# A change to a kernel

A Trainium2 kernel in raw Bass. Each change is traced through the code before it is run; then its result is given, and at the end why.

## The inputs

The reference program's inputs, by name, type and shape:

~~~text
x: float32 [8, 128, 256]
ctx_2048: float32 [8, 128, 256]
mask_BxS2_bk0: bool [8, 128]
g_xattn: float32 [2]
g_ffn: float32 [2]
L0_ffn_gate_w: float32 [256, 8]
L0_ffn_gate_b: float32 [8]
L0_ffn_w1: float32 [8, 256, 1024]
L0_ffn_b1: float32 [8, 1024]
L0_ffn_w2: float32 [8, 1024, 256]
L0_ffn_b2: float32 [8, 256]
L1_ffn_gate_w: float32 [64, 256]
L1_ffn_experts_w1: float32 [64, 176, 256]
L1_ffn_experts_w2: float32 [64, 256, 176]
L1_ffn_shared_gate_up: float32 [704, 256]
L1_ffn_shared_down: float32 [256, 352]
~~~

## The kernel

This version passes the check below. Parts that the changes do not touch are left out, as marked.

~~~python
import concourse.bass as bass
from concourse import mybir
from contextlib import ExitStack
F32 = mybir.dt.float32
F32R = mybir.dt.float32r
U8 = mybir.dt.uint8
ALU = mybir.AluOpType
ACT = mybir.ActivationFunctionType
AX_X = mybir.AxisListType.X
P = 128
B, S, D = 8, 128, 256
KD = D // P
TOK = B * S
HALF = TOK // 2
PAIRS = B // 2
E0, F0, TOP0 = 8, 1024, 2
E1, I1, TOP1, SH1 = 64, 176, 6, 352
EPS = 1e-5
NEG = -1e30
ROUNDS = 8
CH0 = F0 // P
EPR0 = E0 // ROUNDS
EPR1 = E1 // ROUNDS
CH1 = EPR1 * I1 // P
SHC = -(-SH1 // P)
SLOTS = CH1
CSLOTS = 4
SPAN0 = CH0 // 2
UNIT = (2, 2, 1, 1)
GROUPS_BEFORE = tuple(sum(B // u for u in UNIT[:n]) for n in range(4))
AHEAD = 3
COMB_AT = 3
STEPS0, STEPSH, STEPS1 = 2 * CH0 * ROUNDS, 2 * SHC, 2 * CH1 * ROUNDS
BASE_SH = STEPS0
BASE1 = STEPS0 + STEPSH
LAST = STEPS0 + STEPSH + STEPS1
WB_SH = CH0 * ROUNDS
WB1 = WB_SH + 2 * SHC
CREDIT = 2
def loads_before(layer, slot):
    if layer == 0:
        return 0
    return (ROUNDS if slot < CH0 else 0) + (1 if slot < 2 * SHC else 0)
def pieces(t):
    found, row = [], t * P
    while row < (t + 1) * P:
        expert = row // I1
        end = min((expert + 1) * I1, (t + 1) * P)
        found.append((expert, row - t * P, end - t * P))
        row = end
    return found
def spread_loads(slot, chunks):
    return sum(len(pieces(t)) for t in range(chunks) if t % CSLOTS == slot)
def flamingo_kernel(nc, x, ctx, ctx_t, mask, g_xattn, g_ffn, gate0, gate0_b, w0, b1, b2,
                    gate1, w1, w_shared, out):
    comb_rows = nc.dram_tensor("comb_rows", (2, E1, TOK), F32).ap()
    with ExitStack() as stack:
        def sb(name, shape, dt=F32):
            return stack.enter_context(nc.sbuf_tensor(name, shape, dt))
        def sem(name):
            return stack.enter_context(nc.semaphore(name))
        xs = sb("xs", [P, B, D])
        xn = sb("xn", [P, B, D])
        xn_t = sb("xn_t", [P, KD, TOK])
# ... lines 65 to 69 left out
        ident = sb("ident", [P, P])
# ... lines 71 to 83 left out
        gate_b_sb = sb("gate_b_sb", [E0, 1])
# ... lines 85 to 104 left out
        comb = sb("comb", [P, B, E1])
        comb_t = sb("comb_t", [E1, TOK])
        logit_t = comb_t[0:E0, :]
        comb_b = sb("comb_b", [P, CSLOTS, TOK])
# ... lines 109 to 111 left out
        ps_h = [stack.enter_context(nc.psum_tensor(f"ps_h{i}", [P, HALF], F32)) for i in range(2)]
        ps_a = [stack.enter_context(nc.psum_tensor(f"ps_a{i}", [P, HALF], F32)) for i in range(2)]
        ps_o = [stack.enter_context(nc.psum_tensor(f"ps_o{i}", [P, HALF], F32)) for i in range(4)]
        ps_r = [ps_o[2], ps_o[3], ps_h[0], ps_h[1], ps_a[0], ps_a[1], ps_o[2], ps_o[3]]
        ps_t = ps_h + ps_a
        def shared_banks(s):
            return ps_a if s == 1 else ps_h
        x_in = [sem(f"x_in{q}") for q in range(PAIRS)]
# ... lines 120 to 122 left out
        vec = sem("vec")
        gains_ready, moments_ready, rstd_ready, scale_ready, xn_ready = (
            sem(n) for n in ("gains_ready", "moments_ready", "rstd_ready", "scale_ready", "xn_ready"))
        xn_turned, xn_t_ready, xt_hi_ready = (sem(n) for n in ("xn_turned", "xn_t_ready", "xt_hi_ready"))
        xt_lo_ready = [sem("xt_lo_dve_ready"), sem("xt_lo_pool_ready")]
        score0_ready, max_ready, probs_ready, probs_turned, probs_t_ready, read0_ready = (
            sem(n) for n in ("score0_ready", "max_ready", "probs_ready", "probs_turned", "probs_t_ready", "read0_ready"))
        score1_done, score1_ready, read1_ready = (sem(n) for n in ("score1_done", "score1_ready", "read1_ready"))
        logits_done, shifted_ready, expo_ready, comb_ready, comb_turned, comb_t_ready, comb_out = (
            sem(n) for n in ("logits_done", "shifted_ready", "expo_ready", "comb_ready", "comb_turned", "comb_t_ready", "comb_out"))
# ... lines 133 to 135 left out
        up_done, linear_done, act_done, mult_done, hi_done, lo_done, down_done = (
            sem(n) for n in ("up_done", "linear_done", "act_done", "mult_done", "hi_done", "lo_done", "down_done"))
# ... lines 138 to 140 left out
        gated, logit_t_ready = sem("gated"), sem("logit_t_ready")
        first_turned, first_spread_dve, first_spread_act = (
            sem(n) for n in ("first_turned", "first_spread_dve", "first_spread_act"))
        block = stack.enter_context(nc.Block())
        @block.sync
        def _(sp):
            for q in range(PAIRS):
                sp.dma_start(xs[:, 2 * q:2 * q + 2, :], x[2 * q:2 * q + 2].rearrange("b s d -> s b d")).then_inc(x_in[q], 16)
            for q in range(PAIRS):
                sp.dma_start(ctx_tsb[:, 2 * q:2 * q + 2], ctx_t[:, 2 * q:2 * q + 2]).then_inc(ctx_t_in[q], 16)
            sp.dma_start(ctx_sb[:], ctx.rearrange("b s d -> s b d")).then_inc(ctx_in, 16)
            for dst, src in ((gate_sb[0][:], gate0), (gate_sb[1][:], gate1), (gate_b_sb[:], gate0_b.unsqueeze(1)),
                             (b1_sb[:], b1), (b2_sb[:], b2)):
                sp.dma_start(dst, src).then_inc(small_in, 16)
            def load_weights(block, t, split_no):
                if split_no is not None:
                    sp.wait_ge(w_split, split_no)
                sp.dma_start(stage[:, t, :], block).then_inc(w_in[t], 16)
            def spread0(i, part, steps_done):
                if steps_done is not None:
                    sp.wait_ge(mult_done, steps_done)
                sp.dma_start(comb_b[:, part, :], comb_rows[0, i].partition_broadcast(P)).then_inc(comb_in[part], 16)
            def spread1(i, t, steps_done):
                if steps_done is not None:
                    sp.wait_ge(mult_done, steps_done)
                for expert, first, end in pieces(t):
                    sp.dma_start(comb_b[first:end, t % CSLOTS, :],
                                 comb_rows1[i, expert].partition_broadcast(end - first)).then_inc(comb_in[t % CSLOTS], 16)
            def round0(i, first, last):
                for t in range(CH0):
                    if t % SPAN0 == 0 and not (first and t == 0):
                        spread0(i, t // SPAN0, None if first else
                                (i - 1) * (2 * CH0) + (2 * (t + SPAN0) + CREDIT))
                    if not last:
                        load_weights(w0_v[i + 1, t], t, i * CH0 + (t + 1))
                    elif t < 2 * SHC:
                        load_weights(w_shared[t], t, i * CH0 + (t + 1))
                    else:
                        load_weights(w1_v[0, t], t, i * CH0 + (t + 1))
            def round1(i, first, last):
                for t in range(CH1):
                    if t >= CSLOTS:
                        free = i * (2 * CH1) + (BASE1 + 2 * (t - CSLOTS + 1) + CREDIT)
                    elif first:
                        free = STEPS0 + CREDIT
                    else:
                        before = max(u for u in range(CH1) if u % CSLOTS == t)
                        free = (i - 1) * (2 * CH1) + (BASE1 + 2 * (before + 1) + CREDIT)
                    spread1(i, t, free)
                    if not last:
                        load_weights(w1_v[i + 1, t], t, i * CH1 + (WB1 + t + 1))
            w0_v = w0.rearrange("(i t) p n -> i t p n", t=CH0)
            w1_v = w1.rearrange("(i t) p n -> i t p n", t=CH1)
            comb_rows1 = comb_rows[1].rearrange("(i e) t -> i e t", e=EPR1)
            for t in range(CH0):
                load_weights(w0_v[0, t], t, None)
            for t in range(CH0, CH1):
                load_weights(w1_v[0, t], t, None)
            sp.wait_ge(comb_out, 16)
            round0(0, True, False)
            with sp.Fori(1, ROUNDS - 1) as i:
                round0(i, False, False)
            round0(ROUNDS - 1, False, True)
            for t in range(2 * SHC):
                load_weights(w1_v[0, t], t, WB_SH + t + 1)
            sp.wait_ge(comb_out, 32)
            round1(0, True, False)
            with sp.Fori(1, ROUNDS - 1) as i:
                round1(i, False, False)
            round1(ROUNDS - 1, False, True)
            for q in range(PAIRS):
                sp.wait_ge(out_ready, q + 1)
                sp.dma_start(out[2 * q:2 * q + 2].rearrange("b s d -> s b d"), xs[:, 2 * q:2 * q + 2, :]).then_inc(stored, 16)
            sp.wait_ge(stored, 16 * PAIRS)
        @block.gpsimd
        def _(pool):
            pool.memset(zero[:], 0.0).then_inc(const_ready, 1)
            pool.memset(ident[:], 0.0).then_inc(const_ready, 1)
            pool.memset(minus_half[:], -0.5).then_inc(const_ready, 1)
            pool.wait_ge(const_ready, 3)
# ... lines 221 to 234 left out
            def after_step(step):
                return step + 1 + CREDIT
            def lower_norm(n, q):
                pool.wait_ge(xt_hi_ready, PAIRS * n + q + 1)
                cols = slice(q * 2 * S, (q + 1) * 2 * S)
                pool.tensor_tensor(xt_lo[:, :, cols], xn_t[:, :, cols], xt_hi[:, :, cols].bitcast(F32),
                                   ALU.subtract).then_inc(xt_lo_ready[1], 1)
# ... lines 242 to 282 left out
        def _(pe):
            def turn_norm(n, q):
                for b in (2 * q, 2 * q + 1):
                    pe.wait_ge(xn_ready, (0, 1, 3)[n] * B + b + 1)
                    for k in range(KD):
                        m = nc.tensor.transpose(ps_t[q][:, k * 2 * S + (b % 2) * S:k * 2 * S + (b % 2 + 1) * S],
                                                xn[:, b, k * P:(k + 1) * P], ident[:])
                m.then_inc(xn_turned, 1)
            def three(dst, w, w_cols, moving, m_cols, start, stop):
                (hi_w, lo_w), (hi_m, lo_m) = w, moving
                nc.tensor.matmul(dst, w_cols(hi_w), m_cols(hi_m), start=start, stop=False)
                nc.tensor.matmul(dst, w_cols(hi_w), m_cols(lo_m), start=False, stop=False)
                return nc.tensor.matmul(dst, w_cols(lo_w), m_cols(hi_m), start=False, stop=stop)
            def up(dst, t, half, first_col):
                for k in range(KD):
                    m = three(dst, (w_hi, w_lo), lambda w: w[:, t, first_col + k * P:first_col + (k + 1) * P],
                              (xt_hi, xt_lo), lambda v: v[:, k, half * HALF:(half + 1) * HALF], k == 0, k == KD - 1)
                return m
            def down(t, half, start, stop):
                for d in range(KD):
                    m = three(ps_o[2 * d + half][:], (w_hi, w_lo), lambda w: w[:, t, D + d * P:D + (d + 1) * P],
                              (hid_hi, hid_lo), lambda v: v[:, half, :], start, stop)
                m.then_inc(down_done, 1)
            def up_step(half, t, step, block_no):
                if half == 0:
                    pe.wait_ge(w_split, block_no + 1)
                pe.wait_ge(act_done, step + 1)
                up(ps_h[half][:], t, half, 0).then_inc(up_done, 1)
            def round_steps(layer, i, last, begun=0):
                chunks = CH0 if layer == 0 else CH1
                base = 0 if layer == 0 else BASE1
                wbase = 0 if layer == 0 else WB1
                steps = 2 * chunks
                for s in range(steps):
                    ahead = s + 2
                    wrap = ahead >= steps
                    t, half = (ahead % steps) // 2, s % 2
                    if s >= begun and not (last and wrap):
                        up_step(half, t, i * steps + (base + ahead), i * chunks + (wbase + ahead // 2))
                    pe.wait_ge(lo_done, i * steps + (base + s + 1 + CREDIT))
                    down(s // 2, half, begun > 0 and s < 2, last and s >= steps - 2)
            def rounds(layer, first):
                with pe.Fori(first, ROUNDS - 1) as i:
                    round_steps(layer, i, False)
                round_steps(layer, ROUNDS - 1, True)
            def gate0_pair(q):
                pe.wait_ge(xn_t_ready, PAIRS + q + 1)
                for k in range(KD):
                    m = nc.tensor.matmul(ps_o[q // 2][0:E0, (q % 2) * 2 * S:(q % 2 + 1) * 2 * S], gate_sb[0][:, k, :],
                                         xn_t[:, k, q * 2 * S:(q + 1) * 2 * S], start=(k == 0), stop=(k == KD - 1))
                if q % 2:
                    m.then_inc(gated, 1)
            def turn_logits():
                pe.wait_ge(logit_t_ready, 2)
                for b in range(B):
                    m = nc.tensor.transpose(ps_o[2][:, b * E0:(b + 1) * E0], logit_t[:, b * S:(b + 1) * S],
                                            ident[0:E0, 0:E0])
                m.then_inc(logits_done, 1)
            def gate1_pair(q):
                pe.wait_ge(xn_t_ready, PAIRS * 2 + q + 1)
                for b in (2 * q, 2 * q + 1):
                    for k in range(KD):
                        m = nc.tensor.matmul(ps_o[0][:, b * E1:(b + 1) * E1], xn_t[:, k, b * S:(b + 1) * S],
                                             gate_sb[1][:, k, :], start=(k == 0), stop=(k == KD - 1))
                if q == PAIRS - 1:
                    m.then_inc(logits_done, 1)
            def score0(q):
                pe.wait_ge(ctx_t_in[q], 16)
                pe.wait_ge(xn_t_ready, q + 1)
                for b in (2 * q, 2 * q + 1):
                    for k in range(KD):
                        m = nc.tensor.matmul(ps_o[b // 4][:, (b % 4) * S:(b % 4 + 1) * S], xn_t[:, k, b * S:(b + 1) * S],
                                             ctx_tsb[:, b, k, :], start=(k == 0), stop=(k == KD - 1))
                if q % 2:
                    m.then_inc(score0_ready, 1)
            def turn_comb(layer, banks):
                experts = (E0, E1)[layer]
                pe.wait_ge(comb_ready, layer + 1)
                for b in range(B):
                    m = nc.tensor.transpose(banks[b // 4][0:experts, (b % 4) * S:(b % 4 + 1) * S],
                                            comb[:, b, 0:experts], ident[:])
                m.then_inc(comb_turned, 1)
# ... lines 365 to 393 left out
            for g in range(2):
# ... lines 395 to 401 left out
                for b in range(4 * g, 4 * g + 4):
                    nc.tensor.matmul(ps_t[b // 2][:, (b % 2) * D:(b % 2 + 1) * D], probs_t[:, b, :], ctx_sb[:, b, :],
                                     start=True, stop=True).then_inc(read0_ready, 1)
            pe.wait_ge(small_in, 16 * 5)
            turn_norm(1, 0)
            for q in range(1, PAIRS):
                turn_norm(1, q)
                gate0_pair(q - 1)
            gate0_pair(PAIRS - 1)
            for half in range(2):
                pe.wait_ge(xt_lo_ready[half], 2)
                up_step(half, 0, half, 0)
                if half == 0:
                    turn_logits()
            up_step(0, 1, 2, 1)
            pe.wait_ge(comb_ready, 1)
            for g in range(2):
                for b in range(4 * g, 4 * g + 4):
                    m = nc.tensor.matmul(ps_o[2 * g][:, (b % 4) * S:(b % 4 + 1) * S],
                                         comb[:, b, 0:1].broadcast_to([P, P]), ident[:], start=True, stop=True)
                m.then_inc(first_turned, 1)
                if g == 0:
                    turn_comb(0, (ps_o[1], ps_o[3]))
            up_step(1, 1, 3, 1)
            pe.wait_ge(first_spread_dve, 1)
            pe.wait_ge(first_spread_act, 1)
            pe.wait_ge(comb_t_ready, 2)
            round_steps(0, 0, False, begun=2)
            for d in range(KD):
# ... lines 431 to 446 left out
            for q in range(PAIRS):
                pe.wait_ge(xn_ready, 3 * B + q + 3)
                turn_norm(2, q)
                if q > 0:
                    gate1_pair(q - 1)
            gate1_pair(PAIRS - 1)
            for s in range(STEPSH):
                if s < 2:
                    pe.wait_ge(xt_lo_ready[s], 4)
# ... lines 456 to 458 left out
                if s >= 2:
                    pe.wait_ge(act_done, BASE_SH + before + 1 + CREDIT)
                up(shared_banks(s)[0][:], s // 2, s % 2, 0).then_inc(up_done, 1)
                if s % 2 == 0:
                    pe.wait_ge(w_split, WB_SH + SHC + s // 2 + 1)
                if s >= 2:
                    pe.wait_ge(mult_done, BASE_SH + before + 1 + CREDIT)
                up(shared_banks(s)[1][:], SHC + s // 2, s % 2, 0).then_inc(linear_done, 1)
                if s >= 1:
                    pe.wait_ge(lo_done, BASE_SH + s + CREDIT)
                    if s == 1:
                        pe.wait_ge(shifted_ready, 2)
                    down((s - 1) // 2, (s - 1) % 2, s < 3, False)
                if s == COMB_AT:
                    turn_comb(1, ps_a)
            pe.wait_ge(act_done, BASE1 + CREDIT)
            up_step(0, 0, BASE1, WB1)
            pe.wait_ge(mult_done, BASE1 + CREDIT)
# ... lines 477 to 482 left out
        def _(act):
            def norm(n, q):
                act.wait_ge(scale_ready, GROUPS_BEFORE[n] + q + 1)
                for b in range(UNIT[n] * q, UNIT[n] * (q + 1)):
                    nc.scalar.activation(xn[:, b, :], xs[:, b, :], ACT.Identity, bias=shift_n[:, b:b + 1],
                                         scale=rstd[:, b:b + 1]).then_inc(xn_ready, 1)
            def take_turned(n, q):
                act.wait_ge(xn_turned, PAIRS * n + q + 1)
                nc.scalar.activation(xn_t[:, :, q * 2 * S:(q + 1) * 2 * S],
                                     ps_t[q][:].rearrange("p (k t) -> p k t", k=KD), ACT.Copy).then_inc(xn_t_ready, 1)
            def upper_norm(n, q):
                act.wait_ge(xn_t_ready, PAIRS * n + q + 1)
                nc.scalar.activation(xt_hi[:, :, q * 2 * S:(q + 1) * 2 * S],
                                     xn_t[:, :, q * 2 * S:(q + 1) * 2 * S], ACT.Copy).then_inc(xt_hi_ready, 1)
            def exponent(layer):
                act.wait_ge(shifted_ready, layer + 1)
                n = B * (E0, E1)[layer]
                nc.scalar.activation(expo[:, 0:n], logit[:, 0:n], ACT.Exp).then_inc(expo_ready, 1)
            def take_comb(layer, banks):
                experts = (E0, E1)[layer]
                act.wait_ge(comb_turned, layer + 1)
                for g in range(2):
                    nc.scalar.activation(comb_t[0:experts, g * HALF:(g + 1) * HALF], banks[g][0:experts, :], ACT.Copy
                                         ).then_inc(comb_t_ready, 1)
                act.wait_ge(comb_t_ready, 2 * (layer + 1))
                act.dma_start(comb_rows[layer, 0:experts, :], comb_t[0:experts, :]).then_inc(comb_out, 16)
            def upper_half(half, step_no, hidden):
                act.wait_ge(mult_done, step_no + 1 + CREDIT)
                act.wait_ge(down_done, step_no + 1)
                nc.scalar.activation(hid_hi[:, half, :], hidden, ACT.Copy).then_inc(hi_done, 1)
            def activate(half, step_no, func, bias):
                act.wait_ge(up_done, step_no + 1)
                act.wait_ge(lo_done, step_no + 1)
                nc.scalar.activation(ps_a[half][:], ps_h[half][:], func, bias=bias).then_inc(act_done, 1)
            def step(half, step_no, func, bias):
                activate(half, step_no, func, bias)
                upper_half(half, step_no, ps_a[half][:])
            def shared_step(half, step_no, banks):
                act.wait_ge(up_done, step_no + 1)
                act.wait_ge(lo_done, step_no + 1)
                nc.scalar.activation(shared_act[:, half, :], banks[0][:], ACT.Silu).then_inc(act_done, 1)
                upper_half(half, step_no, shared_hid[:, half, :])
            def outputs(layer):
                for half in range(2):
                    act.wait_ge(down_done, (STEPS0, LAST)[layer] - 1 + half + CREDIT)
                    nc.scalar.activation(y_t[:, 0, half * HALF:(half + 1) * HALF], ps_o[half][:], ACT.Copy,
                                         scale=tanh_g[:, 2 + layer:3 + layer]).then_inc(y_ready_act, 1)
            act.dma_start(mask_sb[:], mask.partition_broadcast(P)).then_inc(mask_in, 16)
            act.dma_start(gains[:, 0:2], g_xattn.partition_broadcast(P)).then_inc(gains_in, 16)
            act.dma_start(gains[:, 2:4], g_ffn.partition_broadcast(P)).then_inc(gains_in, 16)
            nc.scalar.preload_act_table(ACT.Exp)
            norm(0, 0)
# ... lines 535 to 540 left out
            take_turned(0, 3)
            act.wait_ge(gains_in, 32)
            nc.scalar.activation(tanh_g[:], gains[:], ACT.Tanh).then_inc(gains_ready, 1)
            for g in range(2):
                act.wait_ge(max_ready, g + 1)
                for b in range(4 * g, 4 * g + 4):
                    nc.scalar.activation(probs[:, b, :], masked[:, b, :], ACT.Exp, bias=neg_max[:, b:b + 1],
                                         scale=float(D) ** -0.5, accum_out=row_sum[:, b:b + 1]).then_inc(probs_ready, 1)
                act.wait_ge(probs_turned, g + 1)
                nc.scalar.activation(probs_t[:, 4 * g:4 * g + 4, :].rearrange("p b s -> p (b s)"), ps_o[2 + g][:],
                                     ACT.Copy).then_inc(probs_t_ready, 1)
            norm(1, 0)
            for q in range(1, PAIRS):
                norm(1, q)
                take_turned(1, q - 1)
                if q > 1:
                    upper_norm(1, q - 2)
            take_turned(1, PAIRS - 1)
            upper_norm(1, PAIRS - 2)
            upper_norm(1, PAIRS - 1)
            act.wait_ge(small_in, 16 * 5)
            for half in range(2):
                act.wait_ge(gated, half + 1)
                nc.scalar.activation(logit_t[:, half * HALF:(half + 1) * HALF], ps_o[half][0:E0, :], ACT.Identity,
                                     bias=gate_b_sb[:]).then_inc(logit_t_ready, 1)
            exponent(0)
            nc.scalar.preload_act_table(ACT.Gelu_apprx_tanh)
            nc.scalar.activation(b1_round[:], b1_sb[:, 0:CH0], ACT.Copy).then_inc(bias_ready, 1)
            act.wait_ge(bias_ready, 1)
            for s in range(2):
                activate(s % 2, s, ACT.Gelu_apprx_tanh, b1_round[:, s // 2:s // 2 + 1])
            take_comb(0, (ps_o[1], ps_o[3]))
            act.wait_ge(first_turned, 2)
            nc.scalar.activation(comb_b[:, 0, HALF:TOK], ps_o[2][:], ACT.Copy).then_inc(first_spread_act, 1)
            for s in range(2):
                upper_half(s % 2, s, ps_a[s % 2][:])
            for s in range(2, 2 * CH0):
                step(s % 2, s, ACT.Gelu_apprx_tanh, b1_round[:, s // 2:s // 2 + 1])
            with act.Fori(1, ROUNDS) as i:
                nc.scalar.activation(b1_round[:], b1_sb[:, bass.ds(i * CH0, CH0)], ACT.Copy).then_inc(bias_ready, 1)
                act.wait_ge(bias_ready, i + 1)
                for s in range(2 * CH0):
                    step(s % 2, i * (2 * CH0) + s, ACT.Gelu_apprx_tanh, b1_round[:, s // 2:s // 2 + 1])
            nc.scalar.preload_act_table(ACT.Sigmoid)
            outputs(0)
            def weigh(b):
                act.wait_ge(score1_done, b + 1)
                if b >= 2:
                    act.wait_ge(read1_ready, b - 1)
                nc.scalar.activation(score1[:, b % 2, :], ps_o[b % 2][:], ACT.Sigmoid, scale=float(S) ** -0.5
                                     ).then_inc(score1_ready, 1)
# ... lines 592 to 609 left out
            weigh(7)
            for b in range(3, B):
                norm(3, b)
                if b >= 6:
                    take_turned(2, b - 6)
            take_turned(2, 2)
            upper_norm(2, 0)
            upper_norm(2, 1)
            take_turned(2, 3)
            upper_norm(2, 2)
            upper_norm(2, 3)
            nc.scalar.preload_act_table(ACT.Exp)
            exponent(1)
            for s in range(STEPSH):
                shared_step(s % 2, BASE_SH + s, shared_banks(s))
                if s == COMB_AT:
                    take_comb(1, ps_a)
            with act.Fori(0, ROUNDS) as i:
                for s in range(2 * CH1):
                    step(s % 2, i * (2 * CH1) + (BASE1 + s), ACT.Silu, 0.0)
            outputs(1)
        @block.vector
        def _(dve):
            count = [0]
            def link(ins):
                count[0] += 1
                ins.then_inc(vec, 1)
                dve.wait_ge(vec, count[0])
            def mark(ins):
                count[0] += 1
                ins.then_inc(vec, 1)
                return count[0]
            def layernorm(n, new_rows, lag):
                unit, groups = UNIT[n], B // UNIT[n]
                rows, stat, moment = {}, {}, {}
                def renew(q):
                    rows[q] = new_rows(q)
                def statistics(q):
                    if rows[q] is not None:
                        dve.wait_ge(vec, rows[q])
                    for b in range(unit * q, unit * (q + 1)):
                        m = nc.vector.bn_stats(stats[:, b, :], xs[:, b, :])
                    stat[q] = mark(m)
                def aggregate(q):
                    dve.wait_ge(vec, stat[q])
                    for b in range(unit * q, unit * (q + 1)):
                        m = nc.vector.bn_aggr(mean_var[:, b, :], stats[:, b, :])
                    moment[q] = mark(m)
                def moments(q):
                    part = slice(unit * q, unit * (q + 1))
                    dve.wait_ge(vec, moment[q])
                    nc.vector.tensor_scalar(mean_var[:, part, 1], mean_var[:, part, 1], EPS, None, ALU.add)
                    nc.vector.tensor_scalar(mean_var[:, part, 0], mean_var[:, part, 0], -1.0, None, ALU.mult
                                            ).then_inc(moments_ready, 1)
                if lag:
                    for q in range(groups + 1):
                        if q < groups:
                            renew(q)
                        if q > 0:
                            aggregate(q - 1)
                        if q < groups:
                            statistics(q)
                        if q > 0:
                            moments(q - 1)
                else:
                    for q in range(groups):
                        renew(q)
                        statistics(q)
                        aggregate(q)
                        moments(q)
            def over(v, n):
                return v.unsqueeze(2).broadcast_to([P, B, n])
            def routed(v, layer):
                return v[:, 0:B * (E0, E1)[layer]].rearrange("p (b e) -> p b e", b=B)
            def lower_norm(n):
                for q in range(PAIRS // 2):
                    dve.wait_ge(xt_hi_ready, PAIRS * n + q + 1)
                    cols = slice(q * 2 * S, (q + 1) * 2 * S)
                    nc.vector.tensor_tensor(xt_lo[:, :, cols], xn_t[:, :, cols], xt_hi[:, :, cols].bitcast(F32),
                                            ALU.subtract).then_inc(xt_lo_ready[0], 1)
            def shift(layer, bank):
                experts = (E0, E1)[layer]
                lg, raw = routed(logit, layer), routed(bank, layer)
                dve.wait_ge(logits_done, layer + 1)
                link(nc.vector.tensor_reduce(row_max[:], raw, AX_X, ALU.max))
                nc.vector.tensor_tensor(lg, raw, over(row_max[:], experts), ALU.subtract).then_inc(shifted_ready, 1)
            def probabilities(layer):
                experts = (E0, E1)[layer]
                ex = routed(expo, layer)
                dve.wait_ge(expo_ready, layer + 1)
                link(nc.vector.tensor_reduce(row_sum[:], ex, AX_X, ALU.add))
                link(nc.vector.reciprocal(row_inv[:], row_sum[:]))
                link(nc.vector.tensor_tensor(pext[layer][:, :, 0:experts], ex, over(row_inv[:], experts), ALU.mult))
            def largest(layer):
                experts, top = ((E0, TOP0), (E1, TOP1))[layer]
                for b in range(B):
                    m = nc.vector.max(top8[:, b, :], pext[layer][:, b, 0:experts])
                link(m)
                link(nc.vector.memset(top8[:, :, top:8], -1.0))
            def take_out(layer):
                for b in range(B):
                    m = nc.vector.match_replace(prep[layer][:, b, :], top8[:, b, :], pext[layer][:, b, :], 0.0)
                link(m)
            def combine(layer):
                experts, top = ((E0, TOP0), (E1, TOP1))[layer]
                ex = routed(expo, layer)
                link(nc.vector.tensor_reduce(row_sum[:], top8[:, :, 0:top], AX_X, ALU.add))
                link(nc.vector.reciprocal(row_inv[:], row_sum[:]))
                link(nc.vector.tensor_tensor(ex, pext[layer][:, :, 0:experts], prep[layer][:, :, 0:experts], ALU.subtract))
                nc.vector.tensor_tensor(comb[:, :, 0:experts], ex, over(row_inv[:], experts), ALU.mult
                                        ).then_inc(comb_ready, 1)
            def lower(half, step_no, hidden):
                dve.wait_ge(hi_done, step_no + 1)
                nc.vector.tensor_tensor(hid_lo[:, half, :], hidden, hid_hi[:, half, :].bitcast(F32),
                                        ALU.subtract).then_inc(lo_done, 1)
            def step(half, step_no, slot, loads):
                dve.wait_ge(act_done, step_no + 1 + CREDIT)
                if loads is not None:
                    dve.wait_ge(comb_in[slot], loads)
                nc.vector.tensor_tensor(ps_a[half][:], ps_a[half][:], comb_b[:, slot, half * HALF:(half + 1) * HALF],
                                        ALU.mult).then_inc(mult_done, 1)
                lower(half, step_no, ps_a[half][:])
            def shared_step(half, step_no, linear_no, banks):
                dve.wait_ge(act_done, step_no + 1 + CREDIT)
                dve.wait_ge(linear_done, linear_no + 1)
                nc.vector.tensor_tensor(shared_hid[:, half, :], banks[1][:], shared_act[:, half, :], ALU.mult
                                        ).then_inc(mult_done, 1)
                lower(half, step_no, shared_hid[:, half, :])
            def outputs(layer):
                for half in range(2):
                    dve.wait_ge(down_done, (STEPS0, LAST)[layer] - 1 + half + CREDIT)
                    nc.vector.tensor_scalar(y_t[:, 1, half * HALF:(half + 1) * HALF], ps_o[2 + half][:],
                                            tanh_g[:, 2 + layer:3 + layer], None, ALU.mult).then_inc(y_ready_dve, 1)
            def loaded(q):
                dve.wait_ge(x_in[q], 16)
                return None
# ... lines 746 to 757 left out
            def add_read1(b):
                dve.wait_ge(read1_ready, b + 1)
                return mark(nc.vector.scalar_tensor_tensor(xs[:, b, :], ps_r[b][:, 0:D],
                                                           tanh_g[:, 1:2], xs[:, b, :], ALU.mult, ALU.add))
            def add_output0(b):
                dve.wait_ge(y_turned, b // 2 + 1)
                return nc.vector.tensor_tensor(xs[:, b, :], ps_t[b // 2][:, (b % 2) * D:(b % 2 + 1) * D], xs[:, b, :],
                                               ALU.add)
            def add_output1(q):
                dve.wait_ge(y_turned, PAIRS + q + 1)
                pair = xs[:, 2 * q:2 * q + 2, :].rearrange("p b d -> p (b d)")
                return nc.vector.tensor_tensor(pair, ps_t[q][:], pair, ALU.add)
# ... lines 770 to 773 left out
            layernorm(0, loaded, lag=False)
            dve.wait_ge(mask_in, 16)
            link(nc.vector.tensor_reduce(valid_u8[:], mask_sb[:], AX_X, ALU.max))
            for g in range(2):
                dve.wait_ge(score0_ready, g + 1)
                part = masked[:, 4 * g:4 * g + 4, :]
                link(nc.vector.copy_predicated(part, mask_sb[:, 4 * g:4 * g + 4, :],
                                               ps_o[g][:].rearrange("p (b s) -> p b s", b=4)))
                link(nc.vector.tensor_reduce(row_max[:, 4 * g:4 * g + 4], part, AX_X, ALU.max))
                nc.vector.tensor_scalar(neg_max[:, 4 * g:4 * g + 4], row_max[:, 4 * g:4 * g + 4], -float(D) ** -0.5, None,
                                        ALU.mult).then_inc(max_ready, 1)
            dve.wait_ge(gains_ready, 1)
            layernorm(1, add_read0, lag=True)
            lower_norm(0)
            shift(0, ps_o[2])
            probabilities(0)
            largest(0)
            take_out(0)
            combine(0)
            dve.wait_ge(first_turned, 1)
            nc.vector.tensor_copy(comb_b[:, 0, 0:HALF], ps_o[0][:]).then_inc(first_spread_dve, 1)
            dve.wait_ge(first_spread_dve, 1)
            for s in range(2 * CH0):
                if s == 1:
                    dve.wait_ge(first_spread_act, 1)
                step(s % 2, s, s // 2 // SPAN0, 16 if s == 2 * SPAN0 else None)
            with dve.Fori(1, ROUNDS) as i:
# ... lines 801 to 803 left out
            outputs(0)
            layernorm(2, lambda b: mark(add_output0(b)), lag=True)
            layernorm(3, add_read1, lag=False)
            lower_norm(1)
            shift(1, ps_o[0])
            probabilities(1)
            shared_step(0, BASE_SH, 0, shared_banks(0))
            largest(1)
            shared_step(1, BASE_SH + 1, 1, shared_banks(1))
            take_out(1)
            shared_step(0, BASE_SH + 2, 2, shared_banks(2))
            combine(1)
            for s in range(3, STEPSH):
                shared_step(s % 2, BASE_SH + s, s, shared_banks(s))
            with dve.Fori(0, ROUNDS) as i:
                for s in range(2 * CH1):
                    chunk, slot = s // 2, s // 2 % CSLOTS
                    layer0 = (ROUNDS - 1, ROUNDS, 0, 0)[slot]
                    loads = (i * (16 * spread_loads(slot, CH1)) + 16 * (layer0 + spread_loads(slot, chunk + 1))
                             if s % 2 == 0 else None)
                    step(s % 2, i * (2 * CH1) + (BASE1 + s), slot, loads)
# ... lines 825 to 827 left out
def kernel(**inputs):
# ... lines 829 to 832 left out
    def up_layout(rows):
        return rows.reshape(-1, P, KD, P).transpose(0, 3, 2, 1).reshape(-1, P, D)
    def padded(rows):
        return np.concatenate([rows, np.zeros((SHC * P - rows.shape[0], rows.shape[1]), rows.dtype)])
# ... lines 837 to 859 left out
    for name, v in arrays.items():
        arrays[name] = v = np.ascontiguousarray(v)
        args[name] = nc.dram_tensor(f"in_{name}", v.shape, mybir.dt.from_np(v.dtype), kind="ExternalInput").ap()
    out = nc.dram_tensor("out_x", (B, S, D), F32, kind="ExternalOutput").ap()
# ... lines 864 to 867 left out
~~~

## The check

Each version is built for the chip and then run in the instruction-level simulator with its race detector on. The run must end, and the outputs must be finite and agree with the reference within bounds. A version can fail by a data race, a semaphore race, a deadlock, NaN or inf, wrong values, a read of memory that it has not written, or a refusal by the build. The simulator fills memory that was never written with NaN and refuses most reads of bytes that still belong to an earlier tile.

## Change 1, to the kernel above

~~~diff
--- before.py
+++ after.py
@@ -29,7 +29,6 @@
 UNIT = (2, 2, 1, 1)
 GROUPS_BEFORE = tuple(sum(B // u for u in UNIT[:n]) for n in range(4))
 AHEAD = 3
-COMB_AT = 3
 STEPS0, STEPSH, STEPS1 = 2 * CH0 * ROUNDS, 2 * SHC, 2 * CH1 * ROUNDS
 BASE_SH = STEPS0
 BASE1 = STEPS0 + STEPSH
@@ -123,7 +122,8 @@
         vec = sem("vec")
         gains_ready, moments_ready, rstd_ready, scale_ready, xn_ready = (
             sem(n) for n in ("gains_ready", "moments_ready", "rstd_ready", "scale_ready", "xn_ready"))
-        xn_turned, xn_t_ready, xt_hi_ready = (sem(n) for n in ("xn_turned", "xn_t_ready", "xt_hi_ready"))
+        xn_turned, xt_hi_ready = sem("xn_turned"), sem("xt_hi_ready")
+        xn_t_ready_act, xn_t_ready_dve = sem("xn_t_ready_act"), sem("xn_t_ready_dve")
         xt_lo_ready = [sem("xt_lo_dve_ready"), sem("xt_lo_pool_ready")]
         score0_ready, max_ready, probs_ready, probs_turned, probs_t_ready, read0_ready = (
             sem(n) for n in ("score0_ready", "max_ready", "probs_ready", "probs_turned", "probs_t_ready", "read0_ready"))
@@ -141,6 +141,11 @@
         gated, logit_t_ready = sem("gated"), sem("logit_t_ready")
         first_turned, first_spread_dve, first_spread_act = (
             sem(n) for n in ("first_turned", "first_spread_dve", "first_spread_act"))
+        def wait_turned(engine, n, q):
+            if n == 0 or q < PAIRS // 2:
+                engine.wait_ge(xn_t_ready_act, (0, PAIRS, PAIRS + PAIRS // 2)[n] + q + 1)
+            else:
+                engine.wait_ge(xn_t_ready_dve, PAIRS // 2 * (n - 2) + q + 1)
         block = stack.enter_context(nc.Block())
         @block.sync
         def _(sp):
@@ -186,9 +191,15 @@
                     else:
                         before = max(u for u in range(CH1) if u % CSLOTS == t)
                         free = (i - 1) * (2 * CH1) + (BASE1 + 2 * (before + 1) + CREDIT)
-                    spread1(i, t, free)
+                    if not (first and t == 0):
+                        spread1(i, t, free)
                     if not last:
                         load_weights(w1_v[i + 1, t], t, i * CH1 + (WB1 + t + 1))
+            def send_comb(layer):
+                experts = (E0, E1)[layer]
+                sp.wait_ge(comb_t_ready, 2 * (layer + 1))
+                sp.dma_start(comb_rows[layer, 0:experts, :], comb_t[0:experts, :]).then_inc(comb_out, 16)
+                sp.wait_ge(comb_out, 16 * (layer + 1))
             w0_v = w0.rearrange("(i t) p n -> i t p n", t=CH0)
             w1_v = w1.rearrange("(i t) p n -> i t p n", t=CH1)
             comb_rows1 = comb_rows[1].rearrange("(i e) t -> i e t", e=EPR1)
@@ -196,14 +207,14 @@
                 load_weights(w0_v[0, t], t, None)
             for t in range(CH0, CH1):
                 load_weights(w1_v[0, t], t, None)
-            sp.wait_ge(comb_out, 16)
+            send_comb(0)
             round0(0, True, False)
             with sp.Fori(1, ROUNDS - 1) as i:
                 round0(i, False, False)
             round0(ROUNDS - 1, False, True)
             for t in range(2 * SHC):
                 load_weights(w1_v[0, t], t, WB_SH + t + 1)
-            sp.wait_ge(comb_out, 32)
+            send_comb(1)
             round1(0, True, False)
             with sp.Fori(1, ROUNDS - 1) as i:
                 round1(i, False, False)
@@ -326,7 +337,7 @@
                     round_steps(layer, i, False)
                 round_steps(layer, ROUNDS - 1, True)
             def gate0_pair(q):
-                pe.wait_ge(xn_t_ready, PAIRS + q + 1)
+                wait_turned(pe, 1, q)
                 for k in range(KD):
                     m = nc.tensor.matmul(ps_o[q // 2][0:E0, (q % 2) * 2 * S:(q % 2 + 1) * 2 * S], gate_sb[0][:, k, :],
                                          xn_t[:, k, q * 2 * S:(q + 1) * 2 * S], start=(k == 0), stop=(k == KD - 1))
@@ -339,7 +350,7 @@
                                             ident[0:E0, 0:E0])
                 m.then_inc(logits_done, 1)
             def gate1_pair(q):
-                pe.wait_ge(xn_t_ready, PAIRS * 2 + q + 1)
+                wait_turned(pe, 2, q)
                 for b in (2 * q, 2 * q + 1):
                     for k in range(KD):
                         m = nc.tensor.matmul(ps_o[0][:, b * E1:(b + 1) * E1], xn_t[:, k, b * S:(b + 1) * S],
@@ -348,13 +359,19 @@
                     m.then_inc(logits_done, 1)
             def score0(q):
                 pe.wait_ge(ctx_t_in[q], 16)
-                pe.wait_ge(xn_t_ready, q + 1)
+                wait_turned(pe, 0, q)
                 for b in (2 * q, 2 * q + 1):
                     for k in range(KD):
                         m = nc.tensor.matmul(ps_o[b // 4][:, (b % 4) * S:(b % 4 + 1) * S], xn_t[:, k, b * S:(b + 1) * S],
                                              ctx_tsb[:, b, k, :], start=(k == 0), stop=(k == KD - 1))
                 if q % 2:
                     m.then_inc(score0_ready, 1)
+            def turn_first(layer, half, bank):
+                pe.wait_ge(comb_ready, layer + 1)
+                for b in range(4 * half, 4 * half + 4):
+                    m = nc.tensor.matmul(bank[:, (b % 4) * S:(b % 4 + 1) * S], comb[:, b, 0:1].broadcast_to([P, P]),
+                                         ident[:], start=True, stop=True)
+                m.then_inc(first_turned, 1)
             def turn_comb(layer, banks):
                 experts = (E0, E1)[layer]
                 pe.wait_ge(comb_ready, layer + 1)
@@ -408,20 +425,14 @@
                 turn_norm(1, q)
                 gate0_pair(q - 1)
             gate0_pair(PAIRS - 1)
+            turn_logits()
             for half in range(2):
                 pe.wait_ge(xt_lo_ready[half], 2)
                 up_step(half, 0, half, 0)
-                if half == 0:
-                    turn_logits()
             up_step(0, 1, 2, 1)
-            pe.wait_ge(comb_ready, 1)
-            for g in range(2):
-                for b in range(4 * g, 4 * g + 4):
-                    m = nc.tensor.matmul(ps_o[2 * g][:, (b % 4) * S:(b % 4 + 1) * S],
-                                         comb[:, b, 0:1].broadcast_to([P, P]), ident[:], start=True, stop=True)
-                m.then_inc(first_turned, 1)
-                if g == 0:
-                    turn_comb(0, (ps_o[1], ps_o[3]))
+            turn_first(0, 0, ps_o[0])
+            turn_comb(0, (ps_o[1], ps_o[3]))
+            turn_first(0, 1, ps_o[2])
             up_step(1, 1, 3, 1)
             pe.wait_ge(first_spread_dve, 1)
             pe.wait_ge(first_spread_act, 1)
@@ -447,9 +458,9 @@
             for q in range(PAIRS):
                 pe.wait_ge(xn_ready, 3 * B + q + 3)
                 turn_norm(2, q)
-                if q > 0:
+                if q in (1, 2):
                     gate1_pair(q - 1)
-            gate1_pair(PAIRS - 1)
+            gate1_pair(2)
             for s in range(STEPSH):
                 if s < 2:
                     pe.wait_ge(xt_lo_ready[s], 4)
@@ -464,13 +475,20 @@
                 if s >= 2:
                     pe.wait_ge(mult_done, BASE_SH + before + 1 + CREDIT)
                 up(shared_banks(s)[1][:], SHC + s // 2, s % 2, 0).then_inc(linear_done, 1)
+                if s == 0:
+                    gate1_pair(3)
+                if s == 5:
+                    pe.wait_ge(first_spread_dve, 2)
+                    pe.wait_ge(first_spread_act, 2)
+                    turn_comb(1, ps_a)
                 if s >= 1:
                     pe.wait_ge(lo_done, BASE_SH + s + CREDIT)
                     if s == 1:
                         pe.wait_ge(shifted_ready, 2)
                     down((s - 1) // 2, (s - 1) % 2, s < 3, False)
-                if s == COMB_AT:
-                    turn_comb(1, ps_a)
+                if s == 4:
+                    for half in range(2):
+                        turn_first(1, half, ps_a[half])
             pe.wait_ge(act_done, BASE1 + CREDIT)
             up_step(0, 0, BASE1, WB1)
             pe.wait_ge(mult_done, BASE1 + CREDIT)
@@ -489,11 +507,18 @@
             def take_turned(n, q):
                 act.wait_ge(xn_turned, PAIRS * n + q + 1)
                 nc.scalar.activation(xn_t[:, :, q * 2 * S:(q + 1) * 2 * S],
-                                     ps_t[q][:].rearrange("p (k t) -> p k t", k=KD), ACT.Copy).then_inc(xn_t_ready, 1)
+                                     ps_t[q][:].rearrange("p (k t) -> p k t", k=KD), ACT.Copy).then_inc(xn_t_ready_act, 1)
             def upper_norm(n, q):
-                act.wait_ge(xn_t_ready, PAIRS * n + q + 1)
+                wait_turned(act, n, q)
                 nc.scalar.activation(xt_hi[:, :, q * 2 * S:(q + 1) * 2 * S],
                                      xn_t[:, :, q * 2 * S:(q + 1) * 2 * S], ACT.Copy).then_inc(xt_hi_ready, 1)
+            def take_logits(half):
+                act.wait_ge(gated, half + 1)
+                nc.scalar.activation(logit_t[:, half * HALF:(half + 1) * HALF], ps_o[half][0:E0, :], ACT.Identity,
+                                     bias=gate_b_sb[:]).then_inc(logit_t_ready, 1)
+            def spread_first(layer, bank):
+                act.wait_ge(first_turned, 2 * layer + 2)
+                nc.scalar.activation(comb_b[:, 0, HALF:TOK], bank[:], ACT.Copy).then_inc(first_spread_act, 1)
             def exponent(layer):
                 act.wait_ge(shifted_ready, layer + 1)
                 n = B * (E0, E1)[layer]
@@ -504,8 +529,6 @@
                 for g in range(2):
                     nc.scalar.activation(comb_t[0:experts, g * HALF:(g + 1) * HALF], banks[g][0:experts, :], ACT.Copy
                                          ).then_inc(comb_t_ready, 1)
-                act.wait_ge(comb_t_ready, 2 * (layer + 1))
-                act.dma_start(comb_rows[layer, 0:experts, :], comb_t[0:experts, :]).then_inc(comb_out, 16)
             def upper_half(half, step_no, hidden):
                 act.wait_ge(mult_done, step_no + 1 + CREDIT)
                 act.wait_ge(down_done, step_no + 1)
@@ -550,19 +573,18 @@
                 nc.scalar.activation(probs_t[:, 4 * g:4 * g + 4, :].rearrange("p b s -> p (b s)"), ps_o[2 + g][:],
                                      ACT.Copy).then_inc(probs_t_ready, 1)
             norm(1, 0)
-            for q in range(1, PAIRS):
-                norm(1, q)
-                take_turned(1, q - 1)
-                if q > 1:
-                    upper_norm(1, q - 2)
-            take_turned(1, PAIRS - 1)
-            upper_norm(1, PAIRS - 2)
-            upper_norm(1, PAIRS - 1)
+            take_turned(1, 0)
+            norm(1, 1)
+            take_turned(1, 1)
+            norm(1, 2)
+            norm(1, 3)
+            upper_norm(1, 0)
+            upper_norm(1, 1)
             act.wait_ge(small_in, 16 * 5)
-            for half in range(2):
-                act.wait_ge(gated, half + 1)
-                nc.scalar.activation(logit_t[:, half * HALF:(half + 1) * HALF], ps_o[half][0:E0, :], ACT.Identity,
-                                     bias=gate_b_sb[:]).then_inc(logit_t_ready, 1)
+            take_logits(0)
+            upper_norm(1, 2)
+            upper_norm(1, 3)
+            take_logits(1)
             exponent(0)
             nc.scalar.preload_act_table(ACT.Gelu_apprx_tanh)
             nc.scalar.activation(b1_round[:], b1_sb[:, 0:CH0], ACT.Copy).then_inc(bias_ready, 1)
@@ -570,10 +592,9 @@
             for s in range(2):
                 activate(s % 2, s, ACT.Gelu_apprx_tanh, b1_round[:, s // 2:s // 2 + 1])
             take_comb(0, (ps_o[1], ps_o[3]))
-            act.wait_ge(first_turned, 2)
-            nc.scalar.activation(comb_b[:, 0, HALF:TOK], ps_o[2][:], ACT.Copy).then_inc(first_spread_act, 1)
-            for s in range(2):
-                upper_half(s % 2, s, ps_a[s % 2][:])
+            upper_half(0, 0, ps_a[0][:])
+            spread_first(0, ps_o[2])
+            upper_half(1, 1, ps_a[1][:])
             for s in range(2, 2 * CH0):
                 step(s % 2, s, ACT.Gelu_apprx_tanh, b1_round[:, s // 2:s // 2 + 1])
             with act.Fori(1, ROUNDS) as i:
@@ -610,20 +631,23 @@
             weigh(7)
             for b in range(3, B):
                 norm(3, b)
-                if b >= 6:
-                    take_turned(2, b - 6)
-            take_turned(2, 2)
-            upper_norm(2, 0)
-            upper_norm(2, 1)
-            take_turned(2, 3)
-            upper_norm(2, 2)
-            upper_norm(2, 3)
-            nc.scalar.preload_act_table(ACT.Exp)
-            exponent(1)
+                if b == 5:
+                    take_turned(2, 0)
+                    take_turned(2, 1)
+                if b == 6:
+                    upper_norm(2, 0)
+            for q in range(1, PAIRS):
+                upper_norm(2, q)
+            nc.scalar.preload_act_table(ACT.Silu)
             for s in range(STEPSH):
                 shared_step(s % 2, BASE_SH + s, shared_banks(s))
-                if s == COMB_AT:
-                    take_comb(1, ps_a)
+                if s == 1:
+                    exponent(1)
+                    nc.scalar.preload_act_table(ACT.Silu)
+                if s == 4:
+                    spread_first(1, ps_a[1])
+            take_comb(1, ps_a)
+            act.wait_ge(comb_t_ready, 4)
             with act.Fori(0, ROUNDS) as i:
                 for s in range(2 * CH1):
                     step(s % 2, i * (2 * CH1) + (BASE1 + s), ACT.Silu, 0.0)
@@ -681,10 +705,14 @@
                 return v.unsqueeze(2).broadcast_to([P, B, n])
             def routed(v, layer):
                 return v[:, 0:B * (E0, E1)[layer]].rearrange("p (b e) -> p b e", b=B)
-            def lower_norm(n):
-                for q in range(PAIRS // 2):
-                    dve.wait_ge(xt_hi_ready, PAIRS * n + q + 1)
-                    cols = slice(q * 2 * S, (q + 1) * 2 * S)
+            def take_turned(n):
+                for q in range(PAIRS // 2, PAIRS):
+                    dve.wait_ge(xn_turned, PAIRS * n + q + 1)
+                    nc.vector.tensor_copy(xn_t[:, :, q * 2 * S:(q + 1) * 2 * S],
+                                          ps_t[q][:].rearrange("p (k t) -> p k t", k=KD)).then_inc(xn_t_ready_dve, 1)
+                    low = q - PAIRS // 2
+                    dve.wait_ge(xt_hi_ready, PAIRS * (n - 1) + low + 1)
+                    cols = slice(low * 2 * S, (low + 1) * 2 * S)
                     nc.vector.tensor_tensor(xt_lo[:, :, cols], xn_t[:, :, cols], xt_hi[:, :, cols].bitcast(F32),
                                             ALU.subtract).then_inc(xt_lo_ready[0], 1)
             def shift(layer, bank):
@@ -710,6 +738,9 @@
                 for b in range(B):
                     m = nc.vector.match_replace(prep[layer][:, b, :], top8[:, b, :], pext[layer][:, b, :], 0.0)
                 link(m)
+            def spread_first(layer, bank):
+                dve.wait_ge(first_turned, 2 * layer + 1)
+                nc.vector.tensor_copy(comb_b[:, 0, 0:HALF], bank[:]).then_inc(first_spread_dve, 1)
             def combine(layer):
                 experts, top = ((E0, TOP0), (E1, TOP1))[layer]
                 ex = routed(expo, layer)
@@ -784,14 +815,13 @@
                                         ALU.mult).then_inc(max_ready, 1)
             dve.wait_ge(gains_ready, 1)
             layernorm(1, add_read0, lag=True)
-            lower_norm(0)
+            take_turned(1)
             shift(0, ps_o[2])
             probabilities(0)
             largest(0)
             take_out(0)
             combine(0)
-            dve.wait_ge(first_turned, 1)
-            nc.vector.tensor_copy(comb_b[:, 0, 0:HALF], ps_o[0][:]).then_inc(first_spread_dve, 1)
+            spread_first(0, ps_o[0])
             dve.wait_ge(first_spread_dve, 1)
             for s in range(2 * CH0):
                 if s == 1:
@@ -804,21 +834,25 @@
             outputs(0)
             layernorm(2, lambda b: mark(add_output0(b)), lag=True)
             layernorm(3, add_read1, lag=False)
-            lower_norm(1)
+            take_turned(2)
+            shared_step(0, BASE_SH, 0, shared_banks(0))
             shift(1, ps_o[0])
+            shared_step(1, BASE_SH + 1, 1, shared_banks(1))
             probabilities(1)
-            shared_step(0, BASE_SH, 0, shared_banks(0))
             largest(1)
-            shared_step(1, BASE_SH + 1, 1, shared_banks(1))
+            shared_step(0, BASE_SH + 2, 2, shared_banks(2))
             take_out(1)
-            shared_step(0, BASE_SH + 2, 2, shared_banks(2))
+            shared_step(1, BASE_SH + 3, 3, shared_banks(3))
             combine(1)
-            for s in range(3, STEPSH):
-                shared_step(s % 2, BASE_SH + s, s, shared_banks(s))
+            shared_step(0, BASE_SH + 4, 4, shared_banks(4))
+            spread_first(1, ps_a[0])
+            shared_step(1, BASE_SH + 5, 5, shared_banks(5))
+            dve.wait_ge(first_spread_dve, 2)
+            dve.wait_ge(first_spread_act, 2)
             with dve.Fori(0, ROUNDS) as i:
                 for s in range(2 * CH1):
                     chunk, slot = s // 2, s // 2 % CSLOTS
-                    layer0 = (ROUNDS - 1, ROUNDS, 0, 0)[slot]
+                    layer0 = (ROUNDS - 2, ROUNDS, 0, 0)[slot]
                     loads = (i * (16 * spread_loads(slot, CH1)) + 16 * (layer0 + spread_loads(slot, chunk + 1))
                              if s % 2 == 0 else None)
                     step(s % 2, i * (2 * CH1) + (BASE1 + s), slot, loads)
~~~

### Trace

1. The diff in order.
- `COMB_AT` goes.
- `xn_t_ready` splits into `xn_t_ready_act` and `xn_t_ready_dve`, selected by `wait_turned`.
- SP: `spread1` is skipped for the first t=0. The `comb_t` DMA moves from ACT into `send_comb`.
- PE: `turn_first` is a helper. `turn_logits` comes earlier. `gate1_pair(3)` runs at s=0, layer 1 `turn_first` at s=4, `turn_comb(1, ps_a)` at s=5.
- ACT: transposed copies only for q<2 when n is 1 or 2. Logits, exponent, `spread_first` and `take_comb` are reordered.
- DVE: `take_turned` copies q=2,3 from `ps_a`. Shared steps are reordered, and `layer0` for slot 0 becomes `ROUNDS - 2`.

2. Constants: CH0=8, CH1=11, SHC=3, STEPS0=128, STEPSH=6, BASE_SH=128, BASE1=134, PAIRS=4.

3. Do the split counters agree? ACT increments 4 at n=0, 2 at n=1, 2 at n=2, giving bases 0, 4, 6, as the tuple says. DVE increments 2 per n. For n=1, q=2,3 the waits are 2·(-1)+3=1 and 2; for n=2 they are 3 and 4. Each semaphore has one incrementing engine. The counts close.

4. Layer 0 start, for deadlock. ACT: norm 0, take 0, norm 1, take 1, norm 2, norm 3, upper 0, upper 1. PE: turn 0, turn 1, gate 0, turn 2, gate 1, turn 3, gate 2 (DVE count 1), gate 3. DVE finishes `layernorm(1)`, copies q=2 at `xn_turned` 7, lowers 0 at `xt_hi_ready` 1, copies q=3 at 8, lowers 1 at 2. ACT `take_logits(0)` needs gates 0,1, which need only ACT copies. `upper_norm(1, 2)` and `(1, 3)` need the DVE copies; `take_logits(1)` needs gates 2,3. Then `turn_logits` gets its two increments. No cycle.

5. Who next writes the banks DVE reads? `ps_t[2]`, `ps_t[3]` are `ps_a`. ACT's `activate` overwrites them after `up_done`. PE's first `up_step` followed `xt_lo_ready[0]` at 2, whose second increment is behind both copies in the DVE queue, which is strict FIFO by the Trainium skill's "VectorE" queue depth remarks in "TensorE: Matmul & The Clock Gate". For `ps_h`, both ACT copies precede `upper_norm(1, 0)`, and DVE waits on that. Closed.

6. Is old `xn_t` still read when DVE overwrites it? At n=1 the old reader is `score0` on PE, before the transposes that raise `xn_turned`. At n=2 Pool and ACT read the n=1 data; PE waited both `xt_lo_ready` at 2 long before. Pool's new data is reached through `xt_hi_ready`, which ACT raises after waiting for DVE. Ordered.

7. Layer 0 first spread. PE: `turn_first` to `ps_o[0]`, `turn_comb` to `ps_o[1]`, `ps_o[3]`, `turn_first` to `ps_o[2]`. ACT: `take_comb`, `upper_half(0, ...)` waiting `mult_done` 3, then the spread. Can that stop? DVE step 0 needs only `first_spread_dve` 1 and act 0. DVE waits `first_spread_act` only at s=1, after its lower 0, which needs `hi_done` 1 from that `upper_half`. ACT then spreads and s=1 proceeds. PE waits both spreads and `comb_t_ready` 2 before `down`, so all four banks are free.

8. `comb_t` and its DMA. SP waits `comb_t_ready` 2 or 4, issues, and waits `comb_out` 16 or 32 before reading `comb_rows`. Could ACT overwrite `comb_t` at layer 1 while the first DMA reads it? SP's spreads follow `comb_out` 16, DVE waits their `comb_in`, and ACT waits `mult_done`; ordered. ACT's lost wait on `comb_t_ready` reappears as `act.wait_ge(comb_t_ready, 4)` before it rewrites `ps_a`; at layer 0 its next use of `ps_o` is elsewhere and PE holds the wait.

9. Layer 2 norm handover. ACT at b=5 takes pairs 0,1: PE's turns need norms 0 to 3 plus `xn_ready` 3B+4, all issued. PE does gate 0 after turn 1, gate 1 after turn 2, then turn 3, then gate 2 at DVE count 3. DVE needs only the end of `layernorm(3)`, PE's turns 2 and 3, and upper 0,1. Then s=0 waits `xt_lo_ready[0]` 4, so `ps_a` has been copied before s=1 writes it, and ACT's reads of `ps_h` precede upper 0.

10. Shared steps by hand.
- s=0: PE up into `ps_h`, then gate 3 into `ps_o[0]`, raising `logits_done` to 2. DVE shared 0, then shift.
- s=1: PE up into `ps_a`; the down waits `lo_done` 131 and `shifted_ready` 2, so the late read of `ps_o[0]` is over. DVE shared 1 needs no exponent; ACT shared 1 then exponent; DVE then probabilities.
- s=2,3: DVE largest, shared 2, take_out, shared 3, combine. None needs PE beyond s=3.
- s=4: PE up, down of step 3, then `turn_first` waits `comb_ready` 2, raised before DVE shared 4. Writing `ps_a` is safe: the s=2 and s=3 waits cover act and multiply of step 1.
- ACT after shared 4 waits `first_turned` 4; DVE waits 3. Layer 0 left 2, so both match.
- s=5: PE's ups need step 4's act and multiply, issued before the spreads. PE waits both spreads at 2 before transposing into `ps_a`. ACT shared 5 and DVE shared 5 need only those ups and downs up to step 3. `take_comb` follows. No cycle.
Lines 456 to 458, the last of which defines `before`, are left out; the diff leaves them alone.

11. Are `ps_a` writes in round 0 of layer 1 safe? DVE's read of `ps_a[0]` precedes `first_spread_dve` 2, which PE waits before `comb_turned` 2, which ACT waits. Ordered.

12. Is the synthetic slot 0 spread right? `pieces(0)` is expert 0, rows 0 to 128, as 128<176, so one row fills all partitions. The matmul of broadcast `comb[:, b, 0:1]` with `ident` gives comb[token] on every partition, in four groups of 128 columns per half. Halves match `ps_a[0]` and `ps_a[1]`.

13. Counts on `comb_in[0]`. Layer 0 makes 7 loads. i=0 chunk 0: 6+1=7, already met, data guarded by `first_spread_dve`/`act` 2. Chunk 4 has two pieces (experts 2,3): 6+3=9=7+2. Chunk 8 adds two: 11. i=1 chunk 0: 5+6+1=12=11+1. i=7 keeps the offset. Slots 1 to 3 are unchanged.

14. Is `comb_b` slot 0 free? ACT and DVE write after all layer 0 multiplies, whose DMAs were waited. SP's t=4 reload waits `mult_done` 138, past steps 134,135, which themselves follow both spreads.

15. Operands: DVE and ACT read PSUM and write SBUF in F32; Pool gains no PSUM access. `expo` is written after `shifted_ready` 2. `comb` is rewritten after DVE waited `first_spread_act` 1, behind PE's layer 0 reads. Table preloads surround the exponent.

16. Every place closes. The riskiest new access is PE's `turn_comb(1, ps_a)` over banks just spread, closed by `pe.wait_ge(first_spread_dve, 2)` and its ACT twin. The remaining risk is aliasing in left-out allocations or Pool lines. The forecast is a pass.

Verdict before the run: it passes the check (chance of passing: 88 in 100).

### Result

The version passed the check.

## Why change 1 passed

A near version failed with a data race:

~~~text
RaceCondition: Single-core race (core 0)
WRITE(ps_a0) without proper synchronization with prior op READ(ps_a0) which is Activation instruction #357, but this WRITE is only synchronized with Activation instructions through #355.
Prior Instruction I-3310 : ACT Activation wait:S[comb_turned]>=2 out=[dt.float32@comb_t_set:[[1024, 64], [1, 512]]] in=[dt.float32@ps_a0_set:[[512, 64], [1, 512]], 0, 1, 0] func=ActivationFunctionType.Copy  update:S[comb_t_ready]++1
[cut]
~~~

From that version to this one:

~~~diff
--- before.py
+++ after.py
@@ -30,5 +30,4 @@
 GROUPS_BEFORE = tuple(sum(B // u for u in UNIT[:n]) for n in range(4))
 AHEAD = 3
-COMB_AT = 3
 STEPS0, STEPSH, STEPS1 = 2 * CH0 * ROUNDS, 2 * SHC, 2 * CH1 * ROUNDS
 BASE_SH = STEPS0
@@ -649,4 +648,5 @@
                     spread_first(1, ps_a[1])
             take_comb(1, ps_a)
+            act.wait_ge(comb_t_ready, 4)
             with act.Fori(0, ROUNDS) as i:
                 for s in range(2 * CH1):
~~~

The easiest break is ACT reusing `ps_a[0]` just after `take_comb(1, ps_a)`. The old helper held `act.wait_ge(comb_t_ready, 2 * (layer + 1))` before its DMA. Moving the DMA to SP's `send_comb` moved that wait off ACT. The Fori then opens with `activate`, which writes `ps_a[0]`.

The other waits reach only so far. PE's `up_step(0, 0, BASE1, WB1)` follows `act_done` 136, which shows that shared activation 5 is complete. Counting back on ACT, the order is activation 5, its `hid_hi` copy, then the first `take_comb` copy. That fits the message: the read is #357 and the write is synchronized only through #355. The message prints the reader, a Copy from `ps_a0` to `comb_t` that updates `comb_t_ready`. The writer is cut; it is likely the Fori's first activation.

The added `act.wait_ge(comb_t_ready, 4)` covers both copies: two increments per layer, two layers, all from ACT. The deletion of `COMB_AT` is inert.

The rule that an earlier read on the same engine, here ACT, needs proper synchronization before the bytes are overwritten comes from the message. The skill pages call ScalarE's queue strict FIFO, but between two instructions of one VectorE or ScalarE queue they measure a missing wait only for read-after-write, so whether this write-after-read does harm on the chip is not shown. Layer 0 needs no such wait on ACT: PE waits `comb_t_ready` 2 before `down` writes `ps_o`.

The trace in hindsight. The forecast was right. Step 8 decided it: it noticed ACT's lost `comb_t_ready` wait and named `act.wait_ge(comb_t_ready, 4)` as its return before `ps_a` is rewritten. Step 16 ranked PE's `turn_comb(1, ps_a)` as riskiest, though the near version failed at the place in step 8.

The recount agrees: `comb_in[0]` gets 7 layer 0 loads, then needs 7, 9, 11 and 12; the slot 0 reload waits for 138.

Step 10's waits at s=2 and s=3 rest on the left-out `before`. The printed `lo_done` wait of 134 at s=4 covers the multiply of step 1 without it. Step 6 rests on left-out Pool lines. The pass settles, for the simulator, the doubt about left-out Pool lines and allocations.

To carry over. When a DMA and its wait move from one engine to another, check what else that wait ordered on the old engine, here the reads of a PSUM bank that the same engine soon overwrites, and count how far the remaining semaphores reach.
